# Statistics phase: scratch outputs of the row sums on ScalarE and VectorE, and how far ahead VectorE runs its row sums

A Trainium2 kernel in raw Bass, reviewed for correctness before it was run.

## The reference

~~~python
import numpy as np
import jax
import jax.numpy as jnp
def _softmax(x, axis=-1):
    return jax.nn.softmax(x, axis=axis)
def _gelu(x):
    return jax.nn.gelu(x, approximate=True)
def _silu(x):
    return jax.nn.silu(x)
def _sigmoid(x):
    return jax.nn.sigmoid(x)
def _layernorm(x, axis=-1, eps=1e-5):
    m = jnp.mean(x, axis=axis, keepdims=True)
    v = jnp.var(x, axis=axis, keepdims=True)
    return (x - m) / jnp.sqrt(v + eps)
def _scatter_add(tgt, idx, src, axis=0):
    return tgt.at[idx].add(src)
def _segment_sum(src, seg, n):
    return jax.ops.segment_sum(src, seg, n)
kernel_name = 'mk_conv_preact_d1_conv_nchw64_bc1bca'
def setup_inputs(seed: int = 0):
    np.random.seed(seed)
    _w = jnp.asarray
    def _rec_inputs():
        import jax
        import jax.numpy as jnp
        _gk = jax.random.key(seed)
        x = -7.109e-05 + 0.9999 * jax.random.normal(jax.random.fold_in(_gk, 1), (16, 64, 256, 256), jnp.float32)
        return x
    x = _rec_inputs()
    def _L0_conv_setup():
        import jax, jax.numpy as jnp
        import numpy as np
        EPS = 1e-08
        QMAX = 127.0
        def _act_quant(x):
            xc = jnp.clip(x, -8.0, 8.0)
            s = jnp.maximum(jnp.max(jnp.abs(jax.lax.stop_gradient(xc))), EPS) / QMAX
            x_int = jnp.clip(jnp.round(xc / s), -QMAX, QMAX)
            return xc + jax.lax.stop_gradient(x_int * s - xc)
        def _weight_quant(w):
            s = jnp.maximum(jnp.mean(jnp.abs(w), axis=(1, 2, 3), keepdims=True), EPS)
            w_q = jnp.clip(jnp.round(w / s), -1.0, 1.0)
            return w + jax.lax.stop_gradient(w_q * s - w)
        key = jax.random.key(seed)
        k1, k2 = jax.random.split(key)
        x = jax.random.normal(k1, (16, 64, 256, 256), dtype=jnp.float32)
        w = jax.random.normal(k2, (64, 64, 1, 1), dtype=jnp.float32) * np.sqrt(2.0 / 64.0)
        return {'x': x, 'weight': w}
    _L0_conv_all = _L0_conv_setup()
    _L0_conv_in = {k: v for k, v in _L0_conv_all.items() if k in ('weight', )}
    del _L0_conv_all
    return {
        "x": x,
        "L0_conv_weight": _L0_conv_in["weight"],
    }
def reference(x, L0_conv_weight):
    import jax
    import jax.numpy as jnp
    def _L0_conv_ref(x, weight):
        import jax, jax.numpy as jnp
        import numpy as np
        EPS = 1e-08
        QMAX = 127.0
        def _act_quant(x):
            xc = jnp.clip(x, -8.0, 8.0)
            s = jnp.maximum(jnp.max(jnp.abs(jax.lax.stop_gradient(xc))), EPS) / QMAX
            x_int = jnp.clip(jnp.round(xc / s), -QMAX, QMAX)
            return xc + jax.lax.stop_gradient(x_int * s - xc)
        def _weight_quant(w):
            s = jnp.maximum(jnp.mean(jnp.abs(w), axis=(1, 2, 3), keepdims=True), EPS)
            w_q = jnp.clip(jnp.round(w / s), -1.0, 1.0)
            return w + jax.lax.stop_gradient(w_q * s - w)
        xq = _act_quant(x)
        wq = _weight_quant(weight)
        return jax.lax.conv_general_dilated(xq, wq, window_strides=(1, 1), padding=((0, 0), (0, 0)), lhs_dilation=(1, 1), rhs_dilation=(1, 1), dimension_numbers=('NCHW', 'OIHW', 'NCHW'), feature_group_count=1)
    def _gn(v, G=32, eps=1e-5):
        B_, C_, H_, W_ = v.shape
        g = v.reshape(B_, G, C_ // G, H_, W_)
        m = jnp.mean(g, axis=(2, 3, 4), keepdims=True)
        s = jnp.var(g, axis=(2, 3, 4), keepdims=True)
        return ((g - m) / jnp.sqrt(s + eps)).reshape(v.shape)
    def _ln_c(v, eps=1e-6):
        m = jnp.mean(v, axis=1, keepdims=True)
        s = jnp.var(v, axis=1, keepdims=True)
        return (v - m) / jnp.sqrt(s + eps)
    def _ln_t(v, eps=1e-5):
        m = jnp.mean(v, axis=-1, keepdims=True)
        s = jnp.var(v, axis=-1, keepdims=True)
        return (v - m) / jnp.sqrt(s + eps)
    def _to_tokens(v):
        B_, C_, H_, W_ = v.shape
        return v.reshape(B_, C_, H_ * W_).transpose(0, 2, 1)
    def _from_tokens(t, like):
        B_, C_, H_, W_ = like.shape
        return t.transpose(0, 2, 1).reshape(B_, C_, H_, W_)
    x = x + _L0_conv_ref(_gn(x), L0_conv_weight)
    return x
_drawn_inputs = setup_inputs
def setup_inputs(seed=0):
    import zlib
    import numpy as np
    out = dict(_drawn_inputs(seed))
    spreads = {}
    factors = {}
    for name, (base, spread) in spreads.items():
        noise = np.random.default_rng([zlib.crc32(name.encode()), seed]).standard_normal(out[name].shape)
        drawn = base * np.exp(spread * noise) if base else spread * noise
        out[name] = jnp.asarray(drawn.astype(out[name].dtype))
    for name, factor in factors.items():
        out[name] = (out[name] * factor).astype(out[name].dtype)
    return out
~~~

## The kernel before

This version failed with a data race:

~~~text
RaceCondition: Single-core race (core 0)
WRITE(levels) without proper synchronization with prior op WRITE(levels) which is Activation instruction #3, but this WRITE is only synchronized with Activation instructions through #0.
Prior Instruction I-494 : ACT Activation wait:S[loaded0]>=16 out=[dt.float32@levels_set:[[8192, 128], [1, 1920]], dt.float32@act_sums_set:[[8, 128], [1, 1]]] in=[dt.float32@ring_set+2176:[[32768, 128], [1, 1920]], 0, 1, 0] func=ActivationFunctionType.Copy  update:S[act_summed]++1
Current Instruction I-505 : ACT Activation wait:S[loaded1]>=R[Activation_tmp_502] out=[dt.float32@levels_set:[[8192, 128], [1, 1920]], dt.float32@act_sums_set+1:[[8, 128], [1, 1]]] in=[dt.float32@ring_set+6272:[[32768, 128], [1, 1920]], 0, 1, 0] func=ActivationFunctionType.Copy  update:S[act_summed]++1
~~~

~~~python
from contextlib import ExitStack
import concourse.bass as bass
from concourse import mybir
ALU = mybir.AluOpType
ACT = mybir.ActivationFunctionType
AX_X = mybir.AxisListType.X
F32 = mybir.dt.float32
BF16 = mybir.dt.bfloat16
P = 128
COLS = 4096
SLOTS = 8
BANK = 512
HALF = COLS // 2
GROUPS_NORM = 32
GN_EPS = 1e-5
QUANT_EPS = 1e-8
QMAX = 127.0
CLIP = 8.0
ROUND = 1.5 * 2**23
RELOAD_LAG = 3
PAIRED = 1088
def preact_quant_conv_kernel(nc: bass.Bass, x: bass.AP, weight: bass.AP, out: bass.AP):
    B, C, H, W = x.shape
    PIX = H * W
    CO = weight.shape[0]
    assert CO == C and 2 * C == P and P % C == 0
    group_size = (C // GROUPS_NORM) * PIX
    GP = group_size // COLS
    GC = P // GP
    CHUNKS = B * C * PIX // (P * COLS)
    TURNS = CHUNKS // SLOTS
    TILES = B * C // P
    TC = PIX // COLS
    CH_G = C // GROUPS_NORM
    KC = P // (CH_G * GC)
    assert GP == 32 and GC == 4 and CHUNKS == TILES * KC == TILES * TC and TC % SLOTS == 0
    x_flat = x.rearrange("b c h w -> (b c h w)")
    x_groups = x_flat.rearrange("(k p f) -> k p f", p=P, f=COLS)
    x_rows = x_flat.rearrange("(t p c f) -> t c p f", t=TILES, p=P, f=COLS)
    out_rows = out.rearrange("b c h w -> (b c h w)").rearrange("(t p c f) -> t c p f", t=TILES, p=P, f=COLS)
    w_rows = weight.rearrange("o i a b -> o (i a b)")
    with ExitStack() as ctx:
        def sb(name, shape, dt=F32):
            return ctx.enter_context(nc.sbuf_tensor(name, shape, dt))
        def sem(name):
            return ctx.enter_context(nc.semaphore(name))
        ring = sb("ring", [P, SLOTS, COLS])
        levels = sb("levels", [P, 2, COLS])
        rounded = sb("rounded", [P, 2, COLS], BF16)
        clipped = sb("clipped", [P, 2, COLS], BF16)
        act_junk = levels[:, 0, 0:COLS - 2 * PAIRED]
        dve_junk = levels[:, 1, 0:PAIRED]
        act_sums = sb("act_sums", [P, SLOTS])
        dve_sums = sb("dve_sums", [P, SLOTS])
        group_stats = sb("group_stats", [P, 2, CHUNKS])
        square_sums = sb("square_sums", [P, CHUNKS])
        square_maxs = sb("square_maxs", [P, CHUNKS])
        var_eps = sb("var_eps", [P, CHUNKS])
        std = sb("std", [P, CHUNKS])
        work = sb("work", [P, 2, CHUNKS])
        largest = sb("largest", [P, 1])
        peak = sb("peak", [1, 2])
        amax = sb("amax", [P, 8])
        act_affine = sb("act_affine", [P, 2, TILES])
        tile_affine = sb("tile_affine", [P, 2, 1])
        out_scale = sb("out_scale", [P, 1])
        w_wide = sb("w_wide", [P, P])
        w_small = sb("w_small", [P, 4])
        w_below = sb("w_below", [P, P])
        w_tern = sb("w_tern", [P, P], BF16)
        w_lhsT = sb("w_lhsT", [P, P], BF16)
        ident = sb("ident", [P, P])
        ident_bf = sb("ident_bf", [P, P], BF16)
        neg_mean_of = sb("neg_mean_of", [P, P])
        ones_row = sb("ones_row", [1, P])
        pick = clipped[:, :, :].rearrange("p b n -> p (b n)").bitcast(F32)[:, 0:KC * (P + GC * CH_G)]
        product = ctx.enter_context(nc.psum_tensor("product", [P, 2, HALF], F32))
        means_ps = product[:, 0, 0:SLOTS]
        w_ps = product[:, 0, BANK:BANK + P]
        var_ps = product[:, 0, 2 * BANK:2 * BANK + CHUNKS]
        row_ps = product[0:1, 0, 3 * BANK:3 * BANK + P]
        peak_ps = product[:, 1, 0:1]
        picked_ps = product[:, 1, BANK:BANK + 2 * TILES].rearrange("p (s t) -> p s t", s=2)
        w_cleared = sem("w_cleared")
        w_loaded = sem("w_loaded")
        zeroed = sem("zeroed")
        consts_ready = sem("consts_ready")
        w_tern_ready = sem("w_tern_ready")
        w_transposed = sem("w_transposed")
        w_lhsT_ready = sem("w_lhsT_ready")
        loaded = [sem(f"loaded{s}") for s in range(SLOTS)]
        act_summed = sem("act_summed")
        dve_summed = sem("dve_summed")
        mean_made = sem("mean_made")
        mean_kept = sem("mean_kept")
        squared = sem("squared")
        maxed = sem("maxed")
        var_made = sem("var_made")
        var_kept = sem("var_kept")
        std_guess = sem("std_guess")
        rstd_kept = sem("rstd_kept")
        picked = sem("picked")
        rows_maxed = sem("rows_maxed")
        row_turned = sem("row_turned")
        peak_kept = sem("peak_kept")
        peak_spread = sem("peak_spread")
        amax_guess = sem("amax_guess")
        quant_ready = sem("quant_ready")
        vec_step = sem("vec_step")
        tile_affine_set = sem("tile_affine_set")
        scaled = sem("scaled")
        round_done = sem("round_done")
        clip_done = sem("clip_done")
        multiplied = sem("multiplied")
        combined = sem("combined")
        stored = [sem(f"stored{s}") for s in range(SLOTS)]
        block = ctx.enter_context(nc.Block())
        @block.sync
        def _(sp):
            for s in range(SLOTS):
                sp.dma_start(ring[:, s, :], x_groups[s]).then_inc(loaded[s], 16)
            with sp.Fori(1, TURNS) as turn:
                for s in range(SLOTS):
                    sp.wait_ge(maxed, turn * SLOTS + (s - SLOTS + 1))
                    sp.dma_start(ring[:, s, :], x_groups[turn * SLOTS + s]).then_inc(loaded[s], 16)
            for s in range(SLOTS):
                sp.wait_ge(maxed, CHUNKS - SLOTS + s + 1)
                sp.dma_start(ring[:, s, :], x_rows[0, s]).then_inc(loaded[s], 16)
            def row_tile(t, first=False, last=False):
                for c in range(TC):
                    s = c % SLOTS
                    sp.wait_ge(combined, t * (2 * TC) + 2 * (c + 1))
                    sp.dma_start(out_rows[t, c], ring[:, s, :]).then_inc(stored[s], 16)
                    n = c - RELOAD_LAG + SLOTS
                    if (first and n < SLOTS) or (last and n >= TC):
                        continue
                    s = n % SLOTS
                    sp.wait_ge(stored[s], t * (16 * TC // SLOTS) + 16 * (n // SLOTS))
                    src = x_rows[t, n] if n < TC else x_rows[t + 1, n - TC]
                    sp.dma_start(ring[:, s, :], src).then_inc(loaded[s], 16)
            row_tile(0, first=True)
            with sp.Fori(1, TILES - 1) as t:
                row_tile(t)
            row_tile(TILES - 1, last=True)
            for s in range(SLOTS):
                sp.wait_ge(stored[s], 16 * CHUNKS // SLOTS)
        @block.gpsimd
        def _(pool):
            pool.memset(w_wide[:, :], 0.0).then_inc(w_cleared, 1)
            pool.memset(ident[:, :], 0.0).then_inc(zeroed, 1)
            pool.memset(ident_bf[:, :], 0.0).then_inc(zeroed, 1)
            pool.memset(pick, 0.0).then_inc(zeroed, 1)
            pool.wait_ge(zeroed, 3)
            for m in (ident, ident_bf):
                pool.affine_select(out=m[:, :], in_=m[:, :], compare_op=ALU.not_equal, fill=1.0, base=0,
                                   pattern=[[-1, P]], channel_multiplier=1).then_inc(consts_ready, 1)
            step = P + CH_G * GC
            spots = pick.rearrange("p (k n) -> p k n", n=step)[:, :, 0:CH_G * GC]
            spots = spots.rearrange("p k (j e) -> p k j e", e=CH_G)
            pool.affine_select(out=spots, in_=spots, compare_op=ALU.not_equal, fill=1.0, base=0,
                               pattern=[[0, KC], [-GP, GC], [0, CH_G]], channel_multiplier=1).then_inc(consts_ready, 1)
        CONSTS = 2 + 1 + 1 + GC
        @block.scalar
        def _(act):
            act.wait_ge(w_cleared, 1)
            for b in range(2):
                rows = slice(b * C, (b + 1) * C)
                act.dma_start(w_wide[rows, rows], w_rows).then_inc(w_loaded, 16)
            def row_sums(s, loads):
                act.wait_ge(loaded[s], loads)
                nc.scalar.activation(act_junk, ring[:, s, 2 * PAIRED:COLS], ACT.Copy,
                                     accum_out=act_sums[:, s:s + 1]).then_inc(act_summed, 1)
            def squares(s, k):
                act.wait_ge(mean_kept, k + 1)
                nc.scalar.activation(ring[:, s, :], ring[:, s, :], ACT.Square,
                                     bias=group_stats[:, 0, bass.ds(k, 1)],
                                     accum_out=square_sums[:, bass.ds(k, 1)]).then_inc(squared, 1)
            row_sums(0, 16)
            def turn_of_ring(turn, last=False):
                for s in range(SLOTS):
                    if s + 1 < SLOTS:
                        row_sums(s + 1, turn * 16 + 16)
                    elif not last:
                        row_sums(0, turn * 16 + 32)
                    squares(s, turn * SLOTS + s)
            with act.Fori(0, TURNS - 1) as turn:
                turn_of_ring(turn)
            turn_of_ring(TURNS - 1, last=True)
            act.wait_ge(var_kept, 1)
            nc.scalar.activation(std[:, :], var_eps[:, :], ACT.Sqrt).then_inc(std_guess, 1)
            act.wait_ge(peak_spread, 1)
            nc.scalar.activation(amax[:, 0:1], peak_ps, ACT.Sqrt).then_inc(amax_guess, 1)
            act.wait_ge(quant_ready, 1)
            def row_tile(t, first=False):
                nc.scalar.activation(tile_affine[:, :, :], act_affine[:, :, bass.ds(t, 1)],
                                     ACT.Copy).then_inc(tile_affine_set, 1)
                act.wait_ge(tile_affine_set, t + 1)
                for c in range(TC):
                    s = c % SLOTS
                    act.wait_ge(loaded[s], t * (16 * TC // SLOTS) + 16 * (TURNS + c // SLOTS + 1))
                    if not (first and c < 2):
                        act.wait_ge(round_done, t * TC + (c - 1))
                    nc.scalar.activation(levels[:, c % 2, :], ring[:, s, :], ACT.Identity,
                                         bias=tile_affine[:, 1, :],
                                         scale=tile_affine[:, 0, :]).then_inc(scaled, 1)
            row_tile(0, first=True)
            with act.Fori(1, TILES) as t:
                row_tile(t)
        @block.vector
        def _(dve):
            steps = [0]
            def then(instruction):
                steps[0] += 1
                instruction.then_inc(vec_step, 1)
                dve.wait_ge(vec_step, steps[0])
            nc.vector.memset(ones_row[:, :], 1.0).then_inc(consts_ready, 1)
            then(nc.vector.memset(neg_mean_of[:, :], 0.0))
            for g in range(GC):
                rows = slice(g * GP, (g + 1) * GP)
                nc.vector.memset(neg_mean_of[rows, rows], -1.0 / group_size).then_inc(consts_ready, 1)
            dve.wait_ge(w_loaded, 32)
            then(nc.vector.tensor_reduce(w_small[:, 0:1], w_wide[:, :], AX_X, ALU.add,
                                         apply_absolute_value=True))
            then(nc.vector.tensor_scalar(w_small[:, 1:2], w_small[:, 0:1], 1.0 / C, QUANT_EPS, ALU.mult, ALU.max))
            then(nc.vector.tensor_scalar(w_small[:, 2:3], w_small[:, 1:2], 0.5, None, ALU.mult))
            then(nc.vector.tensor_scalar(w_small[:, 3:4], w_small[:, 1:2], -0.5, None, ALU.mult))
            then(nc.vector.tensor_scalar(w_below[:, :], w_wide[:, :], w_small[:, 3:4], None, ALU.is_lt))
            nc.vector.scalar_tensor_tensor(w_tern[:, :], w_wide[:, :], w_small[:, 2:3], w_below[:, :],
                                           ALU.is_gt, ALU.subtract).then_inc(w_tern_ready, 1)
            dve.wait_ge(w_transposed, 1)
            nc.vector.tensor_copy(w_lhsT[:, :], w_ps).then_inc(w_lhsT_ready, 1)
            def row_sums(s, loads):
                dve.wait_ge(loaded[s], loads)
                nc.vector.scalar_tensor_tensor(dve_junk, ring[:, s, 0:PAIRED], 0.0, ring[:, s, PAIRED:2 * PAIRED],
                                               ALU.add, ALU.add,
                                               accum_out=dve_sums[:, s:s + 1]).then_inc(dve_summed, 1)
            def keep_mean(s, k):
                dve.wait_ge(mean_made, k + 1)
                nc.vector.tensor_copy(group_stats[:, 0, bass.ds(k, 1)], means_ps[:, s:s + 1]).then_inc(mean_kept, 1)
            def maxima(s, k):
                dve.wait_ge(squared, k + 1)
                nc.vector.tensor_reduce(square_maxs[:, bass.ds(k, 1)], ring[:, s, :], AX_X, ALU.max).then_inc(maxed, 1)
            row_sums(0, 16)
            keep_mean(0, 0)
            def turn_of_ring(turn, last=False):
                for s in range(SLOTS):
                    k = turn * SLOTS + s
                    final = last and s + 1 == SLOTS
                    if not final:
                        row_sums((s + 1) % SLOTS, turn * 16 + 16 * (1 + (s + 1) // SLOTS))
                        keep_mean((s + 1) % SLOTS, k + 1)
                    maxima(s, k)
            with dve.Fori(0, TURNS - 1) as turn:
                turn_of_ring(turn)
            turn_of_ring(TURNS - 1, last=True)
            half_rstd = group_stats[:, 1, :]
            dve.wait_ge(var_made, 1)
            nc.vector.tensor_scalar(var_eps[:, :], var_ps, -1.0, GN_EPS, ALU.mult, ALU.add).then_inc(var_kept, 1)
            dve.wait_ge(std_guess, 1)
            then(nc.vector.reciprocal(work[:, 0, :], std[:, :]))
            then(nc.vector.tensor_tensor(work[:, 1, :], work[:, 0, :], var_eps[:, :], ALU.mult))
            then(nc.vector.tensor_tensor(work[:, 0, :], work[:, 1, :], std[:, :], ALU.add))
            nc.vector.reciprocal(half_rstd, work[:, 0, :]).then_inc(rstd_kept, 1)
            dve.wait_ge(rstd_kept, 1)
            then(nc.vector.tensor_tensor(work[:, 0, :], square_maxs[:, :], half_rstd, ALU.mult))
            then(nc.vector.tensor_tensor(work[:, 1, :], work[:, 0, :], half_rstd, ALU.mult))
            nc.vector.tensor_reduce(largest[:, :], work[:, 1, :], AX_X, ALU.max).then_inc(rows_maxed, 1)
            dve.wait_ge(row_turned, 1)
            then(nc.vector.tensor_reduce(peak[:, 0:1], row_ps, AX_X, ALU.max))
            then(nc.vector.tensor_scalar(peak[:, 0:1], peak[:, 0:1], 4.0, CLIP * CLIP, ALU.mult, ALU.min))
            nc.vector.tensor_scalar(peak[:, 1:2], peak[:, 0:1], QUANT_EPS * QUANT_EPS, None,
                                    ALU.max).then_inc(peak_kept, 1)
            dve.wait_ge(amax_guess, 1)
            then(nc.vector.reciprocal(amax[:, 1:2], amax[:, 0:1]))
            then(nc.vector.tensor_tensor(amax[:, 2:3], amax[:, 1:2], peak_ps, ALU.mult))
            then(nc.vector.tensor_tensor(amax[:, 3:4], amax[:, 2:3], amax[:, 0:1], ALU.add))
            then(nc.vector.reciprocal(amax[:, 4:5], amax[:, 3:4]))
            then(nc.vector.tensor_scalar(amax[:, 5:6], amax[:, 4:5], 4.0 * QMAX, None, ALU.mult))
            dve.wait_ge(picked, 1)
            then(nc.vector.tensor_scalar(act_affine[:, 0, :], picked_ps[:, 1, :], amax[:, 5:6], None, ALU.mult))
            then(nc.vector.tensor_tensor(act_affine[:, 1, :], act_affine[:, 0, :], picked_ps[:, 0, :], ALU.mult))
            nc.vector.tensor_scalar(out_scale[:, :], amax[:, 3:4], 0.5 / QMAX, w_small[:, 1:2],
                                    ALU.mult, ALU.mult).then_inc(quant_ready, 1)
            dve.wait_ge(quant_ready, 1)
            def quantise(b, k, first=False):
                dve.wait_ge(scaled, k + 1)
                nc.vector.tensor_scalar(rounded[:, b, :], levels[:, b, :], ROUND, -ROUND,
                                        ALU.add, ALU.add).then_inc(round_done, 1)
                dve.wait_ge(round_done, k + 1)
                if not first:
                    dve.wait_ge(multiplied, k * 2 - 2)
                nc.vector.tensor_scalar(clipped[:, b, :], rounded[:, b, :], QMAX, -QMAX,
                                        ALU.min, ALU.max).then_inc(clip_done, 1)
            def combine(s, k):
                for h in range(2):
                    cols = slice(h * HALF, (h + 1) * HALF)
                    dve.wait_ge(multiplied, k * 2 + h + 1)
                    nc.vector.scalar_tensor_tensor(ring[:, s, cols], product[:, h, :], out_scale[:, :],
                                                   ring[:, s, cols], ALU.mult, ALU.add).then_inc(combined, 1)
            quantise(0, 0, first=True)
            def row_tile(t, first=False, last=False):
                for c in range(TC):
                    k = t * TC + c
                    if not (last and c + 1 == TC):
                        quantise((c + 1) % 2, k + 1, first=first and c < 1)
                    combine(c % SLOTS, k)
            row_tile(0, first=True)
            with dve.Fori(1, TILES - 1) as t:
                row_tile(t)
            row_tile(TILES - 1, last=True)
        @block.tensor
        def _(pe):
            pe.wait_ge(consts_ready, CONSTS)
            pe.wait_ge(w_tern_ready, 1)
            pe.matmul(w_ps, w_tern[:, :], ident_bf[:, :], start=True, stop=True).then_inc(w_transposed, 1)
            def mean(s, k):
                out_col = means_ps[:, s:s + 1]
                pe.wait_ge(act_summed, k + 1)
                pe.matmul(out_col, neg_mean_of[:, :], act_sums[:, s:s + 1], start=True, stop=False)
                pe.wait_ge(dve_summed, k + 1)
                pe.matmul(out_col, neg_mean_of[:, :], dve_sums[:, s:s + 1],
                          start=False, stop=True).then_inc(mean_made, 1)
            with pe.Fori(0, TURNS) as turn:
                for s in range(SLOTS):
                    mean(s, turn * SLOTS + s)
            pe.wait_ge(squared, CHUNKS)
            pe.matmul(var_ps, neg_mean_of[:, :], square_sums[:, :], start=True, stop=True).then_inc(var_made, 1)
            pe.wait_ge(rstd_kept, 1)
            stats = group_stats[:, :, :].rearrange("p s (t k) -> p s t k", k=KC)
            for k in range(KC):
                mm = pe.matmul(picked_ps, pick[:, k * P:(k + 1) * P], stats[:, :, :, k],
                               start=(k == 0), stop=(k == KC - 1))
            mm.then_inc(picked, 1)
            pe.wait_ge(rows_maxed, 1)
            pe.matmul(row_ps, largest[:, :], ident[:, :], start=True, stop=True).then_inc(row_turned, 1)
            pe.wait_ge(peak_kept, 1)
            pe.matmul(peak_ps, ones_row[:, :], peak[:, 1:2], start=True, stop=True).then_inc(peak_spread, 1)
            pe.wait_ge(w_lhsT_ready, 1)
            pe.wait_ge(quant_ready, 1)
            def row_tile(t, first=False):
                for c in range(TC):
                    k = t * TC + c
                    pe.wait_ge(clip_done, k + 1)
                    for h in range(2):
                        if not (first and c == 0):
                            pe.wait_ge(combined, k * 2 + (h - 1))
                        for n in range(HALF // BANK):
                            col = h * HALF + n * BANK
                            mm = pe.matmul(product[:, h, n * BANK:(n + 1) * BANK], w_lhsT[:, :],
                                           clipped[:, c % 2, col:col + BANK], start=True, stop=True)
                        mm.then_inc(multiplied, 1)
            row_tile(0, first=True)
            with pe.Fori(1, TILES) as t:
                row_tile(t)
_INS = ['x', 'L0_conv_weight']
_OUTS = [((16, 64, 256, 256), 'float32')]
def kernel(**inputs):
    import numpy as _np
    import concourse.bacc as _bacc
    from concourse import mybir as _mybir
    from concourse.bass_utils import run_bass_kernel_spmd as _run
    nc = _bacc.Bacc("TRN2", target_bir_lowering=False, num_devices=1)
    arrays, args = {}, []
    for name in _INS:
        a = _np.ascontiguousarray(inputs[name])
        arrays[f"in_{name}_dram"] = a
        args.append(nc.dram_tensor(f"in_{name}_dram", a.shape, _mybir.dt.from_np(a.dtype), kind="ExternalInput").ap())
    for i, (shape, dtype) in enumerate(_OUTS):
        dt = _mybir.dt.from_np(_np.dtype(dtype))
        args.append(nc.dram_tensor(f"out_{i}_dram", shape, dt, kind="ExternalOutput").ap())
    preact_quant_conv_kernel(nc, *args)
    r = _run(nc, [arrays], core_ids=[0])
    return r.results[0]["out_0_dram"]
~~~

## The change

The change removes the reported write-after-write race on `levels`. Each engine's discarded row-sum output gets two alternating scratch halves, so a half is rewritten only after a semaphore chain has covered its previous writer. VectorE's row sums also move to two chunks ahead of the maxima, so the mean of the next chunk is usually ready when VectorE copies it out. The semaphores, the partial sums and the arithmetic stay as they were.

~~~diff
--- before.py
+++ after.py
@@ -47,10 +47,10 @@
         ring = sb("ring", [P, SLOTS, COLS])
         levels = sb("levels", [P, 2, COLS])
         rounded = sb("rounded", [P, 2, COLS], BF16)
         clipped = sb("clipped", [P, 2, COLS], BF16)
-        act_junk = levels[:, 0, 0:COLS - 2 * PAIRED]
-        dve_junk = levels[:, 1, 0:PAIRED]
+        act_junk = [levels[:, 0, b * HALF:b * HALF + COLS - 2 * PAIRED] for b in range(2)]
+        dve_junk = [levels[:, 1, b * HALF:b * HALF + PAIRED] for b in range(2)]
         act_sums = sb("act_sums", [P, SLOTS])
         dve_sums = sb("dve_sums", [P, SLOTS])
         group_stats = sb("group_stats", [P, 2, CHUNKS])
         square_sums = sb("square_sums", [P, CHUNKS])
@@ -167,9 +167,9 @@
                 rows = slice(b * C, (b + 1) * C)
                 act.dma_start(w_wide[rows, rows], w_rows).then_inc(w_loaded, 16)
             def row_sums(s, loads):
                 act.wait_ge(loaded[s], loads)
-                nc.scalar.activation(act_junk, ring[:, s, 2 * PAIRED:COLS], ACT.Copy,
+                nc.scalar.activation(act_junk[s % 2], ring[:, s, 2 * PAIRED:COLS], ACT.Copy,
                                      accum_out=act_sums[:, s:s + 1]).then_inc(act_summed, 1)
             def squares(s, k):
                 act.wait_ge(mean_kept, k + 1)
                 nc.scalar.activation(ring[:, s, :], ring[:, s, :], ACT.Square,
@@ -230,9 +230,9 @@
             dve.wait_ge(w_transposed, 1)
             nc.vector.tensor_copy(w_lhsT[:, :], w_ps).then_inc(w_lhsT_ready, 1)
             def row_sums(s, loads):
                 dve.wait_ge(loaded[s], loads)
-                nc.vector.scalar_tensor_tensor(dve_junk, ring[:, s, 0:PAIRED], 0.0, ring[:, s, PAIRED:2 * PAIRED],
+                nc.vector.scalar_tensor_tensor(dve_junk[s % 2], ring[:, s, 0:PAIRED], 0.0, ring[:, s, PAIRED:2 * PAIRED],
                                                ALU.add, ALU.add,
                                                accum_out=dve_sums[:, s:s + 1]).then_inc(dve_summed, 1)
             def keep_mean(s, k):
                 dve.wait_ge(mean_made, k + 1)
@@ -240,15 +240,16 @@
             def maxima(s, k):
                 dve.wait_ge(squared, k + 1)
                 nc.vector.tensor_reduce(square_maxs[:, bass.ds(k, 1)], ring[:, s, :], AX_X, ALU.max).then_inc(maxed, 1)
             row_sums(0, 16)
+            row_sums(1, 16)
             keep_mean(0, 0)
             def turn_of_ring(turn, last=False):
                 for s in range(SLOTS):
                     k = turn * SLOTS + s
-                    final = last and s + 1 == SLOTS
-                    if not final:
-                        row_sums((s + 1) % SLOTS, turn * 16 + 16 * (1 + (s + 1) // SLOTS))
+                    if not (last and s + 2 >= SLOTS):
+                        row_sums((s + 2) % SLOTS, turn * 16 + 16 * (1 + (s + 2) // SLOTS))
+                    if not (last and s + 1 >= SLOTS):
                         keep_mean((s + 1) % SLOTS, k + 1)
                     maxima(s, k)
             with dve.Fori(0, TURNS - 1) as turn:
                 turn_of_ring(turn)
~~~

## The check

The check is the build for the chip, then a run in the instruction-level simulator with its race detector on. The run must end, and the outputs must be finite and agree with the reference within bounds. The ways it can end:

A. it passes
B. a data race: two accesses to the same memory (SBUF, PSUM or DRAM) that nothing orders, a PSUM bank conflict among them
C. a semaphore race: a wait that different increments can meet, or an increment or clear that is not ordered with a wait and can change what the wait sees
D. deadlock or hang: instructions wait on each other for ever, whether the build finds the cycle, the simulator stops, or the run times out
E. NaN or inf turns up in an output or on the way
F. wrong values: finite, but they differ from the reference by more than the check allows
G. a read of memory that was never written or still holds another tile's data, or an access out of bounds
H. the build refuses the kernel: no space, an operand or instruction that the hardware rules do not allow, or a check of the builder such as low-precision accumulation
I. the chip stops the program with an error

## The review, before the run

**Scratch in `levels`.** The ScalarE halves are columns 0..1919 and 2048..3967 of plane 0. The VectorE halves are 0..1087 and 2048..3135 of plane 1. All are disjoint.
- ScalarE runs sums(0), sums(1), squares(0), sums(2). Before sums(2), `act.wait_ge(mean_kept, k + 1)` with k=0 is met by keep_mean(0). That waited for `mean_made`, whose matmul waited for `act_summed >= 1`. So sums(0) is covered, and the reported race is closed.
- VectorE's sums(k+2) follows keep_mean(k), whose `mean_made >= k+1` covers sums(k). SLOTS is 8, so parity survives the wrap.
- Later ScalarE writes of `levels` follow `quant_ready`. Safe.

**Sum columns.** VectorE's sums(k+2) rewrites the column that PE read for chunk k-6, and ScalarE's sums(k+1) the column for chunk k-7. Both are covered by the same chain.

**Counts.**
- TURNS=16, CHUNKS=128.
- At s=6 and 7 VectorE waits for `turn*16+32`, which is the next turn's load. The final turn skips s+2>=8.
- Sums run 2+14*8+8+6 = 128 times. keep_mean runs 1+15*8+7 = 128 times.
- PE consumes 128 of each.

**Deadlock.** sums(k+2) precedes maxima(k) and needs the slot freed by maxima(k-6), which is already done. keep_mean(k+1) needs ScalarE's sums(k+1), issued before squares(k). There is no cycle.

**Ring.** `squares` overwrites a slot only after `mean_kept`, which covers both readers. A reload waits for `maxed`, which covers squares. Safe.

**PSUM bank 0 (least trust).** `means_ps = product[:, 0, 0:SLOTS]` puts eight columns in one 2 KiB bank. PE writes column k+1 while VectorE may be reading column k. The bytes differ but the bank and quadrants do not. The Trainium skill's PSUM page says such access by two engines must be ordered by bank and quadrant, since disjoint columns still collide.

The orders available for chunk 1 against keep_mean(0) are these:
- PE's first matmul waits for `act_summed >= 2`. ScalarE issues sums(1) before squares(0), so before any wait on `mean_kept`. Nothing places keep_mean(0) before this matmul.
- PE's second matmul waits for `dve_summed >= 2`. VectorE now runs `row_sums(0, 16)`, `row_sums(1, 16)`, `keep_mean(0, 0)`. The increment that releases the matmul comes from the instruction just before the copy.
- In the other direction, keep_mean(0) waits only for `mean_made >= 1`, which says nothing of chunk 1.

In general, mean(k+1) is ordered only after keep_mean(k-1). In the old VectorE order, sums(k+1) came after keep_mean(k), which ordered the second matmul. The first was already loose through ScalarE, but the run stopped on `levels` before reaching it.

Overlap in time is also plausible. By the skill's rates, ScalarE needs about 5.5 us per chunk and VectorE nearly 6, so ScalarE tends to be ahead. `dve_summed` then releases the matmul just as the copy begins.

The other PSUM users are clean by bank. `w_ps`, `var_ps`, `row_ps`, `peak_ps` and `picked_ps` have a bank each, and the main loop's halves are four banks each, guarded by `combined`.

**Accumulation.** No other group opens in bank 0 between a chunk's start=True and its stop=True. A later start clears bits but not the finished column's data.

**Other.** `tile_affine` is rewritten while ScalarE's last two reads of it lack a wait. This is a same-engine write after read, and unchanged; a risk. Shapes, dtypes and SBUF use are unchanged, and the earlier version built. The quantiser and normalisation arithmetic match the reference.

The doubt is whether the detector treats PSUM by bank. If it works by bytes alone, this pair passes.

A 0.38, B 0.54, C 0.02, D 0.02, E 0.005, F 0.015, G 0.01, H 0.005, I 0.005

Forecast: B.

## The result

The version failed with a data race.

~~~text
PsumBankConflict: PSUM bank conflict (core 0): DVE READ(product) and the earlier PE WRITE(product) both use PSUM bank 0, partitions 0-31, and nothing orders them: the earlier instruction is PE instruction #4 and engine DVE is only synchronized with PE instructions through #3. Two engines may not access one 2048-byte PSUM bank within the same 32-partition quadrant at the same time, reads included and whether or not their bytes overlap (here partitions 0-127 on PE and 0-127 on DVE): the bank is one single-ported RAM per partition and the hardware does not arbitrate. On trn2 the NEFF runs to completion and NRT reports TRAINIUM_NC_ERROR_TYPE_PSUM_COLLISION (NRT_EXEC_COMPLETED_WITH_ERR, code 1004), a colliding read can return corrupted data and a colliding Activation or DVE write is mostly dropped; measured for every pairing of a PE write, an Activation read or write and a DVE read or write in one block, clean across quadrants and across banks. Order the two with a semaphore wait, or put them on different banks. (neuron-cc's scheduler fences such pairs, in a pass concourse does not run; Tile serializes the accesses to each PSUM bank.)
Prior Instruction I-1656 :  PE Matmult wait:S[act_summed]>=R[PE_tmp_1653] out=[dt.float32@product_set+1:[[4096, 128], [1, 1]]] in=[dt.float32@act_sums_set+1:[[8, 128], [1, 1]], dt.float32@neg_mean_of_set:[[128, 128], [1, 128]]] start_tensor_calc=True stop_tensor_calc=False tile_size=(128, 128) tile_position=(0, 0) 
Current Instruction I-818 : DVE TensorCopy wait:S[mean_made]>=1 out=[dt.float32@group_stats_set:[[256, 128], [1, 1]]] in=[dt.float32@product_set:[[4096, 128], [1, 1]]]  update:S[mean_kept]++1
~~~

## The repair

A later version passed the same check. Against the failing version:

~~~diff
--- before.py
+++ after.py
@@ -62,7 +62,7 @@
         peak = sb("peak", [1, 2])
         amax = sb("amax", [P, 8])
         act_affine = sb("act_affine", [P, 2, TILES])
-        tile_affine = sb("tile_affine", [P, 2, 1])
+        tile_affine = sb("tile_affine", [P, TC // SLOTS, 2, 1])
         out_scale = sb("out_scale", [P, 1])
         w_wide = sb("w_wide", [P, P])
         w_small = sb("w_small", [P, 4])
@@ -75,12 +75,13 @@
         ones_row = sb("ones_row", [1, P])
         pick = clipped[:, :, :].rearrange("p b n -> p (b n)").bitcast(F32)[:, 0:KC * (P + GC * CH_G)]
         product = ctx.enter_context(nc.psum_tensor("product", [P, 2, HALF], F32))
-        means_ps = product[:, 0, 0:SLOTS]
-        w_ps = product[:, 0, BANK:BANK + P]
-        var_ps = product[:, 0, 2 * BANK:2 * BANK + CHUNKS]
-        row_ps = product[0:1, 0, 3 * BANK:3 * BANK + P]
-        peak_ps = product[:, 1, 0:1]
-        picked_ps = product[:, 1, BANK:BANK + 2 * TILES].rearrange("p (s t) -> p s t", s=2)
+        banks = product[:, :, :].rearrange("p h (b n) -> p (h b) n", n=BANK)
+        means_ps = [banks[:, s, 0:1] for s in range(SLOTS)]
+        w_ps = banks[:, SLOTS - 1, 0:P]
+        var_ps = banks[:, 0, 0:CHUNKS]
+        picked_ps = banks[:, 1, 0:2 * TILES].rearrange("p (s t) -> p s t", s=2)
+        row_ps = banks[0:1, 2, 0:P]
+        peak_ps = banks[:, 3, 0:1]
         w_cleared = sem("w_cleared")
         w_loaded = sem("w_loaded")
         zeroed = sem("zeroed")
@@ -192,17 +193,19 @@
             nc.scalar.activation(amax[:, 0:1], peak_ps, ACT.Sqrt).then_inc(amax_guess, 1)
             act.wait_ge(quant_ready, 1)
             def row_tile(t, first=False):
-                nc.scalar.activation(tile_affine[:, :, :], act_affine[:, :, bass.ds(t, 1)],
-                                     ACT.Copy).then_inc(tile_affine_set, 1)
-                act.wait_ge(tile_affine_set, t + 1)
                 for c in range(TC):
+                    h = c // SLOTS
+                    if c % SLOTS == 0:
+                        nc.scalar.activation(tile_affine[:, h, :, :], act_affine[:, :, bass.ds(t, 1)],
+                                             ACT.Copy).then_inc(tile_affine_set, 1)
+                        act.wait_ge(tile_affine_set, t * (TC // SLOTS) + (h + 1))
                     s = c % SLOTS
                     act.wait_ge(loaded[s], t * (16 * TC // SLOTS) + 16 * (TURNS + c // SLOTS + 1))
                     if not (first and c < 2):
                         act.wait_ge(round_done, t * TC + (c - 1))
                     nc.scalar.activation(levels[:, c % 2, :], ring[:, s, :], ACT.Identity,
-                                         bias=tile_affine[:, 1, :],
-                                         scale=tile_affine[:, 0, :]).then_inc(scaled, 1)
+                                         bias=tile_affine[:, h, 1, :],
+                                         scale=tile_affine[:, h, 0, :]).then_inc(scaled, 1)
             row_tile(0, first=True)
             with act.Fori(1, TILES) as t:
                 row_tile(t)
@@ -236,7 +239,7 @@
                                                accum_out=dve_sums[:, s:s + 1]).then_inc(dve_summed, 1)
             def keep_mean(s, k):
                 dve.wait_ge(mean_made, k + 1)
-                nc.vector.tensor_copy(group_stats[:, 0, bass.ds(k, 1)], means_ps[:, s:s + 1]).then_inc(mean_kept, 1)
+                nc.vector.tensor_copy(group_stats[:, 0, bass.ds(k, 1)], means_ps[s]).then_inc(mean_kept, 1)
             def maxima(s, k):
                 dve.wait_ge(squared, k + 1)
                 nc.vector.tensor_reduce(square_maxs[:, bass.ds(k, 1)], ring[:, s, :], AX_X, ALU.max).then_inc(maxed, 1)
@@ -315,7 +318,7 @@
             pe.wait_ge(w_tern_ready, 1)
             pe.matmul(w_ps, w_tern[:, :], ident_bf[:, :], start=True, stop=True).then_inc(w_transposed, 1)
             def mean(s, k):
-                out_col = means_ps[:, s:s + 1]
+                out_col = means_ps[s]
                 pe.wait_ge(act_summed, k + 1)
                 pe.matmul(out_col, neg_mean_of[:, :], act_sums[:, s:s + 1], start=True, stop=False)
                 pe.wait_ge(dve_summed, k + 1)
~~~

## Which parts matter

Each of these was run through the same check:

- only the part of the repair at lines 65 to 65 (from `tile_affine = sb("tile_affine", [P, 2, 1])`) of the failing version: was refused by the build ("AssertionError: activation free size mismatch: AP[0] has 4 elements per partition, AP[1] has 2 elements per partition /   line 372, in kernel: preact_quant_conv_kernel(nc, *args) /   line 163, in preact_quant_conv_kernel: @block.scalar")
- only the part of the repair at lines 195 to 199 (from `nc.scalar.activation(tile_affine[:, :, :], act_affine[:, :, bass.ds(t,`) of the failing version: was refused by the build ("IndexError: too many indices for AP: access pattern is 3-dimensional, but 4 were indexed /   line 374, in kernel: preact_quant_conv_kernel(nc, *args) /   line 163, in preact_quant_conv_kernel: @block.scalar")
- only the part of the repair at lines 239 to 239 (from `nc.vector.tensor_copy(group_stats[:, 0, bass.ds(k, 1)], means_ps[:, s:`) of the failing version: was refused by the build ("AssertionError: tensor_copy partition size mismatch: AP[0] has 128 partitions, AP[1] has 8 partitions /   line 372, in kernel: preact_quant_conv_kernel(nc, *args) /   line 209, in preact_quant_conv_kernel: @block.vector")
- only the part of the repair at lines 318 to 318 (from `out_col = means_ps[:, s:s + 1]`) of the failing version: was refused by the build ("AssertionError: matmul output partition dimension mismatch: expected 128 (lhsT free dimension), but got 8 /   line 372, in kernel: preact_quant_conv_kernel(nc, *args) /   line 312, in preact_quant_conv_kernel: @block.tensor")
- the repair without its part at lines 65 to 65 (from `tile_affine = sb("tile_affine", [P, 2, 1])`) of the failing version: was refused by the build ("IndexError: too many indices for AP: access pattern is 3-dimensional, but 4 were indexed /   line 375, in kernel: preact_quant_conv_kernel(nc, *args) /   line 164, in preact_quant_conv_kernel: @block.scalar")
- the repair without its part at lines 78 to 83 (from `means_ps = product[:, 0, 0:SLOTS]`) of the failing version: was refused by the build ("AssertionError: tensor_copy partition size mismatch: AP[0] has 128 partitions, AP[1] has 8 partitions /   line 374, in kernel: preact_quant_conv_kernel(nc, *args) /   line 211, in preact_quant_conv_kernel: @block.vector")

## Why

**The fault.** `means_ps = product[:, 0, 0:SLOTS]` puts all eight mean columns in the first 2048-byte bank of `product`. PE writes column `s` in `mean(s, k)` and VectorE reads it in `keep_mean(s, k)`. Consecutive chunks use different bytes of the same bank on all 128 partitions, and nothing orders PE's write for chunk 1 against VectorE's read for chunk 0.

**The two instructions.**
- The current instruction waits for `S[mean_made]>=1` and writes `group_stats_set` with no offset. That is the prologue call `keep_mean(0, 0)`.
- The prior one writes `product_set+1`, reads `act_sums_set+1` and has `stop_tensor_calc=False`. That is the first matmul of a chunk with s=1.
- PE issues the `w_ps` matmul, two matmuls for chunk 0, then the first matmul for chunk 1. Counted from one, these are #1, #2, #3 and #4.
- `mean_made` is incremented by the stopping matmul of chunk 0, so waiting for 1 covers PE through #3, as the message says.

**Why no chain exists.**
- PE's #4 waits only for `act_summed >= 2`. ScalarE runs `row_sums(0, 16)`, then sums(1), then `squares(0, 0)`. Its first wait on `mean_kept` is in that `squares`, so sums(1) can complete before the copy of chunk 0's mean.
- `keep_mean(0, 0)` waits for `mean_made >= 1`, which says nothing about chunk 1.

**What the change did.** This gap existed before the change, since ScalarE's order there was the same. The earlier run stopped on `levels` instead. The new VectorE order, sums(0), sums(1), `keep_mean(0, 0)`, removes the order that once held back chunk 1's second matmul as well, and it delays the copy by one row sum. The report is about missing order, and whether that delay affected it is not shown. The `levels` race is not reported again, and the passing version keeps the two-half scratch.

**What the repair does.** `means_ps = [banks[:, s, 0:1] for s in range(SLOTS)]` gives each slot its own bank, with `means_ps[s]` used in `keep_mean` and `mean`. Chunk k+1 is then written in a different bank from the one read for chunk k.

A bank returns after eight chunks. `mean(k+8)` waits for ScalarE's sums(k+8), which follow squares(k+6). Those waited for `mean_kept >= k+7`, so the copy of chunk k is done. This cures the conflict.

Eight mean banks leave none spare, so the other PSUM views share banks with them, and the repair moves each view:
- `w_ps` shares bank 7 with chunk 7. The ScalarE chain above puts that chunk's matmuls after `keep_mean` of chunk 5, and so after VectorE's copy of `w_ps`.
- `var_ps`, `picked_ps`, `row_ps` and `peak_ps` reuse banks 0 to 3 only after `squared` reaches `CHUNKS`, when every mean has been copied.

**Unrelated lines.** The `tile_affine` lines (65, 195 to 199, 204 and 205) do not touch PSUM. In the failing version the rewrite for a tile follows a wait that covers the previous tile's chunks up to c=13, so the reads for c=14 and 15 are unwaited. The two halves close that gap.

**What is not settled.** Every partial run was refused by the build, so those runs show only that the lines depend on each other. Neither the PSUM lines without the `tile_affine` lines, nor the reverse, was run. Whether the check would have objected to `tile_affine` next is unknown. Keeping one bank and making PE wait for `mean_kept >= k` before chunk k's first matmul would also order the pair; not run.

## On a chip

Yes, if the two accesses overlap in time: the Trainium skill's PSUM page says that a PE write and a VectorE read on one bank and quadrant at different columns raise `PSUM_COLLISION`, end with status 1004 and can return wrong data to the reader. A wrong mean would then be used in `squares` and in the final affine. Both accesses are one column wide, so how often they would meet is not known; no chip run is shown.

## The review in hindsight

The review forecast B and named the place that failed. The deciding step was to treat the mean columns as one bank ("The bytes differ but the bank and quadrants do not") and then to ask for each of PE's two matmuls which wait places it after `keep_mean(0)`. Its sentence "ScalarE issues sums(1) before squares(0), so before any wait on `mean_kept`" is the exact gap behind the reported pair. It also saw rightly that the first matmul was already loose before the change.

One emphasis differed from the report. Its timing argument says "`dve_summed` then releases the matmul just as the copy begins", which concerns the second matmul. The tool reported the first, which waits on `act_summed`; the review had listed that one too.

Its 0.38 for a pass rested on whether the detector judges PSUM by bank. The skill page it cited states the hardware rule, and the code cannot show what the detector does, but the check's list of outcomes could: under B it counts "a PSUM bank conflict among them". Reading that line would have justified a smaller share for a pass. The `tile_affine` remark pointed at lines that the repair also changed, though no run shows whether they mattered to the check.

## What to carry to other kernels

When several small PSUM results are packed into one bank, check the order of every write and read by bank and 32-partition quadrant, because unordered accesses by two engines conflict there even at disjoint columns. For a pipelined producer, test each matmul of chunk k+1, the opening one included, against the reader of chunk k, and follow its own wait back through the engine that releases it. When a race has just been fixed, read on past it: the earlier run stopped at the first report, and an older gap can lie behind it.
